# A change to a kernel

A Trainium2 kernel in raw Bass. Each change is traced through the code before it is run; then its result is given, and at the end why.

## The kernel

This version passes the check below. Parts that the changes do not touch are left out, as marked.

~~~python
import concourse.bass as bass
import numpy as np
from concourse import mybir
from contextlib import ExitStack
F32, F16, BF16, U32, I32 = (mybir.dt.float32, mybir.dt.float16, mybir.dt.bfloat16, mybir.dt.uint32,
                            mybir.dt.int32)
ALU = mybir.AluOpType
ACT = mybir.ActivationFunctionType
AX = mybir.AxisListType
class Count:
    def __init__(self, sem):
        self.sem, self.n = sem, 0
    def up(self, ins):
        ins.then_inc(self.sem, 1)
        self.n += 1
def build(nc, A, out):
    P = 128
    B, S, D = A["x"].shape
    KEYS = A["ctx_1024"].shape[1]
    TOKENS = B * S
    TILES = TOKENS // P
    E, _, F = A["L0_ffn_W1"].shape
    K = 2
    FC = F // P
    GT = 4
    GROUPS = TILES // GT
    EPS = 1e-5
    SCALE = float(D) ** -0.5
    CTX_TILES = B * KEYS // P
    REGION = TOKENS + P
    SLOT_TILES = K * TOKENS // P + E - 1
    SPARE = E - 1
    TRASH = (E + SPARE) * P
    PACK = 8
    PACKS = -(-SLOT_TILES // PACK)
    AHEAD = GROUPS // 2
    WHOLE = -(-(AHEAD * GT * K * P - E * (P - 1)) // P) // PACK * PACK
# ... lines 38 to 45 left out
    FIRST = 2 * GT
    assert GT * P == 2 * S and 2 * KEYS == P
    ctx = ExitStack()
    with ctx:
        def sb(name, shape, dt=F32):
            return ctx.enter_context(nc.sbuf_tensor(name, shape, dt))
        def signal(name):
            return ctx.enter_context(nc.semaphore(name))
        bank = [ctx.enter_context(nc.psum_tensor(f"bank{i}", [P, 512], F32)) for i in range(8)]
        slots = nc.dram_tensor("slot_rows", (E * REGION + SPARE * P, ROW), F16).ap()
        slot_words = slots.bitcast(U32)
        w2_sums = nc.dram_tensor("w2_sums", (2, E * D), F32).ap()
        answers = nc.dram_tensor("answers", (TRASH + K * TOKENS, D), F32).ap()
# ... lines 59 to 61 left out
        ans_v = answers[TRASH:, :].rearrange("(k g b p q) d -> k g p b (q d)", k=K, g=GROUPS, b=2, p=P)
# ... lines 63 to 66 left out
        ident = ident_wr[:, 0:P]
# ... lines 68 to 73 left out
        zero_rows = sb("zero_rows", [P, E + SPARE, ROW], F16)
        square_mask = [sb(f"square_mask{n}", [P, 2 * P + 1]) for n in range(2)]
        home_row = sb("home_row", [P, K, B, 2], U32)
# ... lines 77 to 84 left out
        x2 = sb("x2", [P, TILES, D + E])
# ... lines 86 to 103 left out
        sdT = [sb(f"sdT{n}", [c, P]) for n, c in enumerate((FIRST, TILES - FIRST))]
# ... lines 105 to 156 left out
        oh = sb("oh", [P, GROUPS, K, GT, E])
        mask = [sb(f"mask{n}", [P, GT * E], BF16) for n in range(2)]
        pick = sb("pick", [P, K, GT * E])
        pos = sb("pos", [P, 2, K, GT], U32)
        pay = [sb(f"pay{n}", [P, K, GT, ROW], F16) for n in range(2)]
# ... lines 162 to 164 left out
        gate = sb("gate", [P, K, TILES])
        shares = sb("shares", [P, K, GROUPS, GT, E])
# ... lines 167 to 173 left out
        ntri = sb("ntri", [P, E, E])
        ends_at = sb("ends_at", [P, RUNS])
        steps = sb("steps", [P, 2, RUNS])
        ended = sb("ended", [P, RUNS])
        added = sb("added", [P, 2, RUNS])
        place = sb("place", [P, 2, 2])
        row_tab = sb("row_tab", [1, SLOT_TILES], U32)
        packed = sb("packed", [1, PACKS], U32)
        tail = sb("tail", [1, E], U32)
        NX = 11
# ... lines 184 to 189 stand in the diff
        vo_all = vo[:, :, :].rearrange("p c d -> p (c d)")
        squares = vo_all[:, 0:2 * P + 1]
        s2, vv = ([sb(f"{name}_{n}", [P, 1]) for n in range(4)] for name in ("s2", "vv"))
        sd, rs = ([sb(f"{name}_{n}", [P, 2]) for n in range(4)] for name in ("sd", "rs"))
        u, ur = ([cxT[:, n * D:(n + 1) * D] for n in range(at, at + 3)] for at in (0, 3))
        rg = [sb(f"rg_{n}", [P, 1]) for n in range(4)]
        st2 = [sb(f"st2_{n}", [P, 6]) for n in range(4)]
        mv2 = [sb(f"mv2_{n}", [P, 2]) for n in range(4)]
        w_ = [cx[:, n, :] for n in range(3)]
        z = [vo_all[:, n * D:(n + 1) * D] for n in range(3, 3 + NZ)] + [cx[:, n, :] for n in range(3, 3 + NW - NZ)]
        w2_flat = w2f[:, :, :].rearrange("p c d -> p (c d)")
        HG = GROUPS // 2
        ya = [t[:, n * GT * D:(n + 1) * GT * D].rearrange("p (i d) -> p i d", i=GT)
              for t in (w1f, w2_flat) for n in range(GROUPS)]
        ya = [ya[K * g:K * g + K] for g in range(GROUPS)]
# ... lines 205 to 207 left out
        N_TAB = PACKS * PACK
        REGION_TILES = REGION // P
# ... lines 210 to 213 left out
        def repeat(row, n):
            return row.rearrange("p (a d) -> p a d", a=1).to_broadcast([1, n, row.shape[1]])
# ... lines 216 to 240 left out
        SHARE_AT = 16
        offsets_at = {SHARE_AT + 4 + 2 * g: g for g in range(2)}
        def offset_bank(g):
            if g < 2:
                return psX[g]
            return psH[(SLOT_TILES - 5 + g) % 3] if g < 5 else psY[(SLOT_TILES - 8 + g) % 3]
        def group_done(g):
            return (max(g + 1, AHEAD) * GT * K * P + E * (P - 1)) // P
# ... lines 249 to 254 left out
        def group(t, g):
            return t[:, g * GT:(g + 1) * GT, :]
        def by_place(i):
            return i % 2 * 2 + i // 2
        def per_key(t):
            return t.rearrange("p (i a) -> p i a", a=1).to_broadcast([P, GT, KEYS])
        base = bank[5][:, 64:64 + GT * E]
        rows_by = bank[5][:, 128:128 + (LEVELS - 1) * E]
        def pairs(t):
            return t.rearrange("p (b q) d -> p b q d", q=2)
        def as_row(ap, n):
            return ap.rearrange("p (a e) -> p a e", a=1).to_broadcast([ap.shape[0], n, ap.shape[1]])
        ld_wkq, ld_wv, ld_wo, ld_bq, ld_bvo, ld_br, ld_b1, ld_gb, ld_b2, ld_g2, ld_be2 = (
# ... lines 268 to 274 stand in the diff
            "ones_ready", "ident_ready", "zeros_ready", "constants"))
        PE_SETUP = ("wr_mean", "wkq", "ctxT0", "key_col", "wo", "keys0", "key_bias0", "ctxT1", "sdT0", "wvo",
                    "values0", "key_bias1", "keys1", "gains", "sdT1", "values1", "values2")
        ACT_SETUP = ("ctxT0", "key_col", "wo", "keys0", "key_bias0", "sdT0", "ctxT1", "wvo", "vb", "values0",
                     "key_bias1", "keys1", "sdT1", "values1", "values2")
        p_setup, c_setup, c_exp, c_wrc, c_wkq, s_var1, s_guess1, s_sd, s_sel = (signal(n) for n in (
            "pe_setup", "act_setup", "exp_loaded", "wr_centred", "wkq_centred", "var1_eps", "rstd1_guess", "sd1",
            "bias_rows"))
        def from_pe(eng, step):
            eng.wait_ge(p_setup, PE_SETUP.index(step) + 1)
# ... lines 285 to 290 left out
        q_wkq = signal("chain_wkq")
        p_xT, s_xT, p_score, s_smax, s_prob, s_norm, p_pT, s_pT, p_attn, s_var, s_x2, s_guess2, s_xt, s_hi, s_lo, \
            s_mask, p_rank, s_pos, p_base = (signal(n) for n in (
                "pe_xT", "xT", "pe_score", "nmax", "exp", "normed", "pe_pT", "pT", "pe_attn", "var2", "x2",
                "rstd2_guess", "xt", "pay_hi", "pay_lo", "mask", "pe_rank", "pos", "pe_base"))
        s_copy = [signal(f"pay_copy{n}") for n in range(2)]
        s_sc = [signal(f"scatter{n}") for n in range(2)]
        q_stat, q_root1, q_root2, q_max, q_sum, q_top, q_pos, q_scale, q_tab, q_gate = (signal(n) for n in (
            "chain_stat", "chain_root1", "chain_root2", "chain_max", "chain_sum", "chain_top", "chain_pos",
            "chain_scale", "chain_tables", "chain_gate"))
        s_diff, s_gexp, s_gated, s_gate = (signal(n) for n in ("gate_diff", "gate_exp", "gates_in_rows", "gates"))
        s_diag, s_share, p_share, s_shareT, p_off = (signal(n) for n in (
            "be2_diag", "shares", "pe_shares", "sharesT", "pe_offsets"))
        s_gm, s_ss, s_ss3, p_tot, s_tot, s_scale, s_w1x = (signal(n) for n in (
            "gains", "square_sums", "gain_square", "pe_totals", "totals", "scale", "w1_less_last"))
        p_rows, s_rows_, st_sums, ld_off, s_c2, p_low, s_low = (signal(n) for n in (
            "pe_w2_rows", "w2_rows", "w2_sums", "ld_offset", "c2", "pe_low", "low_copied"))
        ld_mean = [signal(f"ld_mean{h}") for h in range(2)]
        s_w2c, s_w2h, s_w2l, s_w1h, s_w1l = (signal(n) for n in (
            "w2_centred", "w2_hi", "w2_lo", "w1_hi", "w1_lo"))
        s_tail, s_zero = signal("tails"), signal("zeroed")
        s_place, p_place, s_tab = (signal(n) for n in ("places", "pe_places", "tables"))
        p_h, s_rh, s_rl, p_y, s_hsum, s_s2, s_vv, s_std1, s_u, s_ur, s_st2, s_ag2, s_std2, s_w, \
            s_rs, s_z = (signal(n) for n in (
                "pe_h", "r_hi", "r_lo", "pe_y", "sum", "square_diag", "var1", "std1",
                "affine", "relu2", "stats2", "aggr2", "std2", "gained", "rstd", "z"))
        s_row = [signal(f"rows{n}") for n in range(NX)]
        s_ans = [signal(f"answer{n}") for n in range(NZ)]
        s_rg = signal("gate_over_sd")
        s_word = [signal(f"words{n}") for n in range(NS)]
        s_backs = [signal(f"back{n}") for n in range(3)]
        s_back_last = signal("back_last_second")
        s_back = [s_backs[max(g - GROUPS + 3, 0)] for g in range(GROUPS)]
        q_res, s_res, s_out = (signal(n) for n in ("chain_result", "result", "stored"))
        def scattered(n):
# ... lines 326 to 331 stand in the diff
                  6: {10: (12,), 11: (13,), 12: (14,), 13: (15,), 21: (16, 17, 18, 19)},
                  7: {1: (20,), 2: (21,), 3: (22,), 4: (23,), 5: (24,), 6: (25,), 7: (26,), 8: (27,), 10: (28,), 11: (29,),
                      12: (30,), 13: (31,)}}
        UP_LO = {7: {14: (3,)}, 8: {4: (4,), 6: (5,), 8: (6,), 10: (7,)}}
        DOWN_SQUARES = {1: (0, 1), 2: (2, 3)}
        UP_SQUARES_MID, UP_SQUARES = {4: (1,)}, {3: (0,), 4: (2, 3)}
# ... lines 338 to 344 stand in the diff
            eng.load(regs, packed[0:1, first:last])
            return [eng.snap(r, min_val=0, max_val=P * ((1 << (BITS * PACK)) - 1)) for r in regs]
        def column(eng, reg, j):
            return eng.snap((reg >> (BITS * (j % PACK))) & ((E - 1) * P), min_val=0, max_val=(E - 1) * P)
        @block.sync
        def sync(eng):
            for h in range(2):
                tiles = slice(h * CTX_TILES // 2, (h + 1) * CTX_TILES // 2)
                eng.dma_start(cx[:, tiles, :], ctx_in[:, tiles, :]).then_inc(ld_ctx[h], 16)
            eng.dma_start(bcol[:, 0:1], A["L0_xattn_bq"].rearrange("(p o) -> p o", o=1)).then_inc(ld_bq, 16)
            def tokens(g):
                eng.dma_start(x[:, g * GT:(g + 1) * GT, :].rearrange("p (b q) d -> p b (q d)", q=2),
                              x_in[:, 2 * g:2 * g + 2, :]).then_inc(ld_x[g], 16)
# ... lines 358 to 369 left out
                eng.dma_start(w1_last[e_], A["L0_ffn_W1"][e_, D - 1:D, :].to_broadcast([P, F])
                              ).then_inc(ld_w1[e_ // H], 16)
            eng.dma_start(b2row[:, :], flat("L0_ffn_b2").rearrange("(o n) -> o n", o=1)).then_inc(ld_b2, 16)
            eng.wait_ge(s_diag, 1)
            for n in range(2):
                for i in range(GT):
                    row = (n * GT + i) * E
                    eng.dma_start(be2_diag[row:row + E, i * D:(i + 1) * D], A["L0_ffn_be2"]).then_inc(ld_be2, 16)
            def rows_of(regs, table, first, least, most):
                n = min(len(regs), table.shape[1] - first)
# ... lines 380 to 395 stand in the diff
                    eng.wait_ge(s_tab, 1)
                    for n in range(2):
                        eng.wait_ge(s_sc[n], scattered(AHEAD - 2 + n))
                    for j in range(NX):
                        tile_rows(j)
                eng.wait_ge(s_lo, g + 1)
                eng.dma_start(pay[g % 2][:, 1, :, 0:2 * D], pay[g % 2][:, 0, :, 0:2 * D]).then_inc(s_copy[g % 2], 16)
                if g in (3, 4):
                    h = g - 3
                    eng.wait_ge(s_rows_, h + 1)
# ... lines 406 to 416 left out
                eng.dma_start(slots[E * REGION:, :].rearrange("(n p) r -> p n r", p=P), zero_rows[:, E:, :]
# ... lines 418 to 420 left out
            def answers_back(g):
                done = min(group_done(g), SLOT_TILES)
                for j in range(done - NZ, done):
                    eng.wait_ge(s_ans[j % NZ], answered(j))
                for k in range(K):
                    eng.dma_start(ya[g][k].rearrange("p (b q) d -> p b (q d)", q=2), ans_v[k, g]).then_inc(
                        s_back_last if g == GROUPS - 1 and k else s_back[g], 16)
            back_at = {}
            for g in range(GROUPS - 2):
                back_at[min(max(max(back_at, default=0) + 2, group_done(g) + NX + 8), SLOT_TILES - 1)] = g
            for j in range(NX, SLOT_TILES):
                if j == NX:
                    eng.wait_ge(s_tail, 1)
                    tails = rows_of(regs[0:E] if NX // E % 2 else regs[E:], tail[:, :], 0, 0, (E - 1) * REGION + TOKENS)
                    for e_ in range(E):
                        eng.dma_start(slots[bass.ds(tails[e_], P), :], zero_rows[:, e_, :]).then_inc(s_zero, 16)
                if j == WHOLE:
                    eng.wait_ge(s_zero, 16 * (E + 1))
                    for n in range(2):
# ... lines 440 to 447 stand in the diff
                eng.wait_ge(s_res, GROUPS + b)
                eng.dma_start(out_v[:, 2 * GROUPS - 2 + b:2 * GROUPS - 1 + b, :, :],
                              pairs(ya[GROUPS - 1][1])[:, b:b + 1, :, :]).then_inc(s_out, 16)
            eng.wait_ge(s_out, 16 * (GROUPS + 1))
        @block.gpsimd
        def gpsimd(eng):
            eng.memset(ones[:, :], 1.0).then_inc(s_ones, 1)
            eng.wait_ge(s_ones, 1)
            eng.affine_select(out=ident[:, :], in_=ones[:, :], compare_op=ALU.is_equal, fill=0.0, base=0,
                              pattern=[[-1, P]], channel_multiplier=1).then_inc(s_ident, 1)
# ... lines 458 to 473 left out
            eng.iota(home_row[:, :, :, :], [[TOKENS, K], [S, B], [1, 2]], base=TRASH, channel_multiplier=2)
# ... lines 475 to 487 left out
            eng.iota(region0[:, :], [[REGION, E]], base=0, channel_multiplier=0, allow_small_or_imprecise_dtypes=True)
# ... lines 489 to 498 left out
            eng.iota(zero_rows[:, :, 2 * D:].bitcast(U32)[:, :, 0], [[P, E + SPARE]], base=0, channel_multiplier=1)
# ... lines 500 to 516 left out
            def payload_out(g, k, i):
# ... lines 518 to 520 left out
                    eng.wait_ge(s_gated, g + 1)
                if i == 0 and k == 1:
                    eng.wait_ge(s_copy[g % 2], 16 * (g // 2 + 1))
                eng.indirect_dma_start(
                    slot_words, bass.IndirectOffsetOnAxis(ap=pos[:, g % 2, k, i:i + 1], axis=0),
                    pay[g % 2][:, k, i, :].bitcast(U32), None).then_inc(s_sc[g % 2], 16)
            for g in range(GROUPS):
                for k in range(K):
                    for i in range(GT):
                        if g < GROUPS - 1 or k == 0:
# ... lines 531 to 537 stand in the diff
                    z[j % NW], None).then_inc(s_ans[j % NZ], 16)
            regs = [eng.alloc_register(f"word_row{n}") for n in range(2 * E)]
            rows = []
            def words(j):
                if j == 0:
                    eng.wait_ge(s_tab, 1)
                    for n in range(2):
                        eng.wait_ge(s_sc[n], scattered(AHEAD - 2 + n))
                if j == WHOLE:
                    eng.wait_ge(s_tab, 2)
# ... lines 548 to 550 left out
                if j % E == 0:
                    half_regs = regs[j // E % 2 * E:(j // E % 2 + 1) * E]
                    table = row_tab[0:1, 0:WHOLE] if j < WHOLE else row_tab[0:1, :]
                    n = min(E, table.shape[1] - j)
                    eng.load(half_regs[0:n], table[:, j:j + n])
                    rows[:] = [eng.snap(r, min_val=0, max_val=E * REGION + (SPARE - 1) * P) for r in half_regs[0:n]]
                if j >= NW:
                    eng.wait_ge(s_ans[(j - NW) % NZ], answered(j - NW))
                eng.dma_start(words_of[:, j % NW, :], slot_words[bass.ds(rows[j % E], P), D:]).then_inc(s_word[j % NS], 16)
            for j in range(LEAD):
                words(j)
# ... lines 562 to 568 stand in the diff
        @block.tensor
        def tensor(eng):
            def mm(dst, lhsT, rhs, start=True, stop=True):
                return eng.matmul(dst, lhsT, rhs, start=start, stop=stop)
            def mm_beside(dst, lhsT, rhs, start=False):
                return eng.matmul(dst, lhsT, rhs, start=start, stop=False, skip_group_check=True)
            done = []
            def ctxT(h):
                eng.wait_ge(ld_ctx[h], 16)
                for c in range(4):
                    t = eng.transpose(bank[2 + h][:, c * P:(c + 1) * P], cx[:, h * 4 + c, :], ident[:, :])
                ends(p_setup, PE_SETUP, f"ctxT{h}", done, t)
            def keys(h):
                from_act(eng, "vb" if h else "ctxT0")
                to = bank[7 if h else 4][:, :]
                ends(p_setup, PE_SETUP, f"keys{h}", done, mm(to, wkq[:, :], cxT[:, h * 512:(h + 1) * 512]))
            def key_bias(h):
                from_act(eng, "ctxT1" if h else "key_col")
                ends(p_setup, PE_SETUP, f"key_bias{h}", done,
                     mm(bank[5][0:TILES, :], kb_col[:, :], cxT[:, h * 512:(h + 1) * 512]))
            def sd_rows(n):
                eng.wait_ge(s_sd, n + 1)
                tiles = slice(0, FIRST) if n == 0 else slice(FIRST, TILES)
                if n == 0:
                    from_act(eng, "ctxT0")
                c = tiles.stop - tiles.start
                ends(p_setup, PE_SETUP, f"sdT{n}", done,
                     eng.transpose(bank[2][0:c, 256:256 + P], dev1[:, tiles], ident[:, :]))
            def values(v):
                tiles = range(3 * v, min(3 * v + 3, CTX_TILES))
# ... lines 599 to 601 left out
                to = bank[7 if v == 1 else 6][:, 0:len(tiles) * (D + E)]
                mm(to, ones[0:1, :], repeat(vb_row[:, :], len(tiles)), stop=False)
                for c, n in enumerate(tiles):
                    t = mm(to[:, c * (D + E):(c + 1) * (D + E)], cxT[:, n * P:(n + 1) * P], wvo[:, :], False,
                           n == tiles[-1])
                ends(p_setup, PE_SETUP, f"values{v}", done, t)
            def xT_(g):
                eng.wait_ge(ld_x[g], 16)
                for i in range(GT):
                    t = eng.transpose(bank[0][:, i * P:(i + 1) * P], x[:, g * GT + i, :], ident[:, :])
                t.then_inc(p_xT, 1)
            def score_bias(g):
# ... lines 614 to 617 left out
                mm(bank[1][:, 0:GT * KEYS], sdT[n][:, :],
                   kb_tile[n][:, g * GT - first:(g + 1) * GT - first, :].rearrange("p i k -> p (i k)"), stop=False)
            def score_of(g, tiles):
                eng.wait_ge(s_xT, g + 1)
                for i in tiles:
                    b = 2 * g + i // 2
                    t = mm(bank[1][:, i * KEYS:(i + 1) * KEYS], xT[g % 2][:, i * P:(i + 1) * P],
                           kq[:, b * KEYS:(b + 1) * KEYS], False, i == GT - 1)
                if GT - 1 in tiles:
# ... lines 627 to 633 left out
            def keep(n):
                for _ in range(n):
                    mm(bank[2][:, 2 * P:], ones_b[:, 0:P], ones_b)
            def probT(g):
                eng.wait_ge(s_norm, g + 1)
                for q in range(2):
                    t = eng.transpose(bank[2][:, q * P:(q + 1) * P], prob[:, 2 * q:2 * q + 2, :].rearrange("p b k -> p (b k)"), ident[:, :])
                t.then_inc(p_pT, 1)
            def attend(g):
                eng.wait_ge(s_pT, g + 1)
                for i in range(GT):
                    b, q = i // 2, i % 2
                    rows = slice(b * KEYS, (b + 1) * KEYS)
                    t = mm_beside(attn(b, q), pT[rows, q, :], vo[rows, g, :])
# ... lines 648 to 675 left out
            def gains():
                eng.wait_ge(ld_gb, 32)
                from_act(eng, "values0")
                ends(p_setup, PE_SETUP, "gains", done,
                     eng.transpose(bank[6][:, 0:2 * NB], gb[:, :], ident[0:2 * NB, 0:2 * NB]))
            def totals():
# ... lines 682 to 684 left out
                mm(bank[6][:, 0:2 * FC + 1], ones[:, :], ss[:, :]).then_inc(p_tot, 1)
            def w_rows(h, part):
                first = h * H * FC
                if part == 0:
# ... lines 689 to 693 left out
                    mm(bank[6 + h][0:2, :], second[:, :], half(b2row, h), stop=False)
                for n in range(first + part * H * FC // 2, first + (part + 1) * H * FC // 2):
                    at_d = (n // FC) % H * D
                    t = mm(bank[6 + h][0:2, at_d:at_d + D], gm[:, n, :], w2f[:, n, :], False,
# ... lines 698 to 708 left out
            def up_low(n):
                to = low_to(n)
                eng.wait_ge(s_w1h, n + 1)
                mm(to, ident_sc[0], unit_in(w1f[:, :], n), stop=False)
                mm(to, minus16, unit(w1h, n), False).then_inc(p_low, 1)
            def down_low(n):
                to = low_to(UP_BY_PE + n)
                eng.wait_ge(s_w2h, n + 1)
                mm(to, ident_sc[1], unit_in(w2_flat, n), stop=False)
                mm(to, minus16, unit(w2h, n), False).then_inc(p_low, 1)
            def places(n):
# ... lines 720 to 724 left out
                to, c = place_bank(n), (WHOLE, N_TAB - WHOLE)[n]
                mm(to[0:1, 0:c], place[0:c, n, 0:1], ident[0:c, 0:c])
                mm(to[0:1, P:P + c // PACK], place[0:c, n, 1:2], digit_of[0:c, 0:c // PACK]).then_inc(p_place, 1)
            eng.wait_ge(s_ones, 1)
            eng.wait_ge(ld_wkq, 48)
            ends(p_setup, PE_SETUP, "wr_mean", done, mm(bank[6][:, 256:256 + E], ones[:, :], wr[:, :]))
            ends(p_setup, PE_SETUP, "wkq", done, mm(bank[0][:, 0:D], WK, WQ))
# ... lines 732 to 734 left out
            ends(p_setup, PE_SETUP, "key_col", done,
                 mm(bank[1][:, 0:TILES], WK, bcol[:, 0:1].to_broadcast([P, TILES])))
            eng.wait_ge(c_wrc, 1)
            eng.wait_ge(ld_wo, 16)
            ends(p_setup, PE_SETUP, "wo", done, mm(bank[6][:, 0:D + E], WO, ident_wr[:, :]))
# ... lines 740 to 747 left out
            mm(bank[7][:, 0:D + E], WV, woT[:, :])
            eng.wait_ge(ld_bvo, 32)
            mm(bank[7][0:1, 256:256 + D + E], bcol[:, 1:2], woT[:, :], stop=False)
            ends(p_setup, PE_SETUP, "wvo", done,
                 mm(bank[7][0:1, 256:256 + D + E], bcol[:, 2:3], ident_wr[:, :], start=False))
# ... lines 753 to 833 left out
            def up(j):
                hi, lo = (xsT[j % NX][:, n, :] for n in range(2))
                eng.wait_ge(s_row[j % NX], 16 * (j // NX + 1))
                for c in range(FC):
                    dst = psH[j % 3][:, c * P:(c + 1) * P]
                    wh, wl = (chunk(t, j, c) for t in (w1h, w1l))
                    mm(dst, wh, hi, True, False)
                    mm(dst, wh, lo, False, False)
                    t = mm(dst, wl, hi, False, True)
                t.then_inc(p_h, 1)
# ... lines 844 to 859 left out
            def chunk(t, j, c, n=P):
                return t[c][:, bass.ds(off[j], n)]
# ... lines 862 to 869 left out
            def shares_turned():
                eng.wait_ge(s_share, 1)
                for g in range(0, GROUPS, 2):
                    t = eng.transpose(psX[0][0:2 * GT * E, g // 2 * P:(g // 2 + 1) * P],
                                      shares[:, 0, g:g + 2, :, :].rearrange("p g i e -> p (g i e)"), ident[:, :])
                t.then_inc(p_share, 1)
            def offset_sums(g):
                if g == 0:
                    eng.wait_ge(ld_be2, 16 * 2 * GT)
                    eng.wait_ge(s_shareT, 1)
                elif 2 <= g < 5:
                    eng.wait_ge(s_rl, SLOT_TILES - 4 + g)
                elif g >= 5:
                    eng.wait_ge(s_u, SLOT_TILES - 7 + g)
                to = offset_bank(g)[:, :]
# ... lines 885 to 894 stand in the diff
            for j in range(2):
                addresses(j)
                up(j)
            eng.wait_ge(s_tab, 2)
            regs += pack_regs(eng, W_PACKS, PACKS)
            eng.wait_ge(s_low, UP_BY_PE + DOWN_BY_PE)
            eng.wait_ge(s_w2l, E - DOWN_BY_PE)
            eng.wait_ge(s_tail, 1)
            for p in range(SLOT_TILES):
                down_hi(p)
                if p + 2 < SLOT_TILES:
                    addresses(p + 2)
                if p + 2 < SLOT_TILES:
# ... lines 908 to 911 left out
                if p in offsets_at:
                    offset_sums(offsets_at[p])
# ... lines 914 to 916 left out
        def scalar(eng):
# ... lines 918 to 932 left out
            def values(v):
                tiles = slice(3 * v, min(3 * v + 3, CTX_TILES))
                n = tiles.stop - tiles.start
                setup(f"values{v}", vo[:, tiles, :],
# ... lines 937 to 940 left out
            def root1_guess(n):
                tiles = slice(0, FIRST) if n == 0 else slice(FIRST, TILES)
                eng.wait_ge(s_var1, n + 1)
                root_guess(ve1[:, tiles], y1[:, tiles], s_guess1)
# ... lines 945 to 950 left out
            def probs(g):
                eng.wait_ge(s_smax, g + 1)
                for i in range(GT):
                    n, to = g * GT + i, by_place(i)
                    t = eng.activation(ex[:, to, :], bank[1][:, i * KEYS:(i + 1) * KEYS], ACT.Exp, bias=nmax[:, i:i + 1],
                                       scale=rstd1[:, n:n + 1], accum_out=psum_[:, to:to + 1])
# ... lines 957 to 960 left out
            def x2_copy(g):
                eng.wait_ge(p_attn, g + 1)
                for b in range(2):
                    t = copy(x2[:, g * GT + 2 * b:g * GT + 2 * b + 2, :],
                             bank[3 + b][:, 0:2 * (D + E)].rearrange("p (q d) -> p q d", q=2))
                t.then_inc(s_x2, 1)
            def xt_(g):
                eng.wait_ge(q_root2, 7 * (g + 1))
                for i in range(GT):
                    t = eng.activation(xt[:, i, :], x2[:, g * GT + i, 0:D], ACT.Identity, bias=nmr2[:, i:i + 1],
# ... lines 971 to 998 left out
            def scaled_ident():
                eng.wait_ge(s_const, 1)
                for n in range(2):
                    eng.activation(ident_sc[n], ident[:, :], ACT.Copy, scale=sc[:, n:n + 1])
# ... lines 1003 to 1110 left out
                eng.activation(vv[j % 4][:, :], s2[j % 4][:, :], ACT.Relu).then_inc(s_vv, 1)
            def std1(j):
                eng.wait_ge(s_vv, j + 1)
                eng.activation(sd1(j), vv[j % 4][:, :], ACT.Sqrt, bias=epsS[:, 0:1], scale=1.0 / F
                               ).then_inc(s_std1, 1)
            def relu2(j):
                eng.wait_ge(s_u, j + 1)
                eng.activation(ur[j % 3], u[j % 3], ACT.Relu).then_inc(s_ur, 1)
            def std2(j):
                eng.wait_ge(s_ag2, j + 1)
# ... lines 1121 to 1127 stand in the diff
                eng.wait_ge(s_rg, j + 1)
                eng.activation(z[j % NW], w_[j % 3], ACT.Copy, scale=rg[j % 4][:, :]).then_inc(s_z, 1)
            w_down_low(0)
            w_down(4)
            w_down_low(1)
            w_down(5)
            w_down(6)
            w_down(7)
            w_down_low(2)
            w_down_low(3)
# ... lines 1138 to 1140 left out
            for p in range(SLOT_TILES + LAG2):
                if 0 < p and p + 1 < SLOT_TILES:
                    relu1(p + 1)
                if 0 <= p - 5 < SLOT_TILES - 4:
                    scaled(p - 5)
                if 0 <= p - 4 < SLOT_TILES:
                    gate_share(p - 4)
                if 0 <= p - 2 < SLOT_TILES:
                    relu2(p - 2)
                if 0 <= p - 3 < SLOT_TILES:
                    std2(p - 3)
                if 0 <= p - 1 < SLOT_TILES:
                    clipped(p - 1)
                if p < SLOT_TILES:
                    sum_(p)
                if p - 4 >= SLOT_TILES - 4:
                    scaled(p - 4)
                if 0 <= p - 1 < SLOT_TILES:
# ... lines 1159 to 1161 left out
            for g in range(GROUPS - 1):
                eng.wait_ge(s_res, g + 1)
                eng.dma_start(out_v[:, 2 * g:2 * g + 2, :, :], pairs(ya[g][1])).then_inc(s_out, 16)
        @block.vector
        def vector(eng):
            stat, root1, root2, smx, sums, tops, poss, scl, tabs, gat = (Count(q) for q in (
                q_stat, q_root1, q_root2, q_max, q_sum, q_top, q_pos, q_scale, q_tab, q_gate))
            def wkq_centred():
                wkq_ = Count(q_wkq)
                from_pe(eng, "wr_mean")
                eng.scalar_tensor_tensor(out=ident_wr[:, D:], in0=bank[6][:, 256:256 + E], scalar=-1.0 / D, in1=wr[:, :],
                                         op0=ALU.mult, op1=ALU.add).then_inc(c_wrc, 1)
# ... lines 1174 to 1180 left out
            def stats1(g):
                eng.wait_ge(ld_x[g], 16)
# ... lines 1183 to 1186 left out
            def newton(k, v, y_, yy, vyy, z, r):
# ... lines 1188 to 1192 left out
                return eng.scalar_tensor_tensor(out=z if k == 2 else r, in0=vyy, scalar=1.5, in1=a, op0=ALU.add,
                                                op1=ALU.mult)
            def var1_(n):
                tiles = slice(0, FIRST) if n == 0 else slice(FIRST, TILES)
                eng.wait_ge(q_stat, stat.n)
                eng.tensor_tensor(apart[:, tiles], st1a[:, tiles, 1], st1a[:, tiles, 4], ALU.subtract)
                stat.up(eng.scalar_tensor_tensor(out=within[:, tiles], in0=st1a[:, tiles, 2], scalar=D * EPS,
                                                 in1=st1a[:, tiles, 5], op0=ALU.add, op1=ALU.add))
                eng.wait_ge(q_stat, stat.n)
                stat.up(eng.scalar_tensor_tensor(out=apart2[:, tiles], in0=apart[:, tiles], scalar=0.25,
                                                 in1=apart[:, tiles], op0=ALU.mult, op1=ALU.mult))
                eng.wait_ge(q_stat, stat.n)
                eng.scalar_tensor_tensor(out=ve1[:, tiles], in0=within[:, tiles], scalar=1.0 / D, in1=apart2[:, tiles],
                                         op0=ALU.mult, op1=ALU.add).then_inc(s_var1, 1)
            def root1_(n):
                tiles = slice(0, FIRST) if n == 0 else slice(FIRST, TILES)
                v, y_, yy, vyy, z, r = (t[:, tiles] for t in (ve1, y1, yy1, vyy1, z1, rstd1))
# ... lines 1210 to 1216 left out
                eng.tensor_tensor(dev1[:, tiles], v, r, ALU.mult).then_inc(s_sd, 1)
                root1.up(eng.tensor_scalar(nrstd1[:, tiles], r, -1.0, None, ALU.mult))
# ... lines 1219 to 1228 left out
            def normed(g):
                eng.wait_ge(s_prob, g + 1)
                sums.up(eng.reciprocal(rsum[:, :], psum_[:, :]))
                eng.wait_ge(q_sum, sums.n)
                eng.tensor_tensor(prob[:, :, :], ex[:, :, :], per_key(rsum[:, :]), ALU.mult).then_inc(s_norm, 1)
            def stats2(g, scores=None):
# ... lines 1235 to 1237 left out
                for i in range(GT):
                    t = eng.bn_stats(st[:, i, :], x2[:, g * GT + i, 0:D])
# ... lines 1240 to 1249 left out
                eng.tensor_scalar(ve2[:, :], mv[:, :, 1], EPS, None, ALU.add).then_inc(s_var, 1)
# ... lines 1251 to 1261 left out
            def logits(g):
                eng.wait_ge(q_root2, root2.n)
                tops.up(eng.tensor_tensor(lg0[:, :, :], group(x2, g)[:, :, D:],
                                          rstd2[:, :].rearrange("p (i a) -> p i a", a=1).to_broadcast([P, GT, E]),
                                          ALU.mult))
            def logits_bias(g):
                eng.wait_ge(q_top, tops.n)
                tops.up(eng.tensor_tensor(lg[:, :, :], lg0[:, :, :],
                                          brow[:, :].rearrange("p (a e) -> p a e", a=1).to_broadcast([P, GT, E]), ALU.add))
# ... lines 1271 to 1287 left out
            def top_hot(g):
                eng.wait_ge(q_top, tops.n)
                for k in range(K):
# ... lines 1291 to 1293 left out
            def top_mask(g):
                eng.wait_ge(q_top, tops.n)
                eng.tensor_tensor(mask[g % 2][:, :].rearrange("p (i e) -> p i e", i=GT), oh[:, g, 0, :, :],
                                  oh[:, g, 1, :, :], ALU.add).then_inc(s_mask, 1)
            def picked(g):
                eng.wait_ge(p_rank, g + 1)
                poss.up(eng.tensor_tensor(pick[:, :, :], oh[:, g, :, :, :].rearrange("p k i e -> p k (i e)"),
                                          base.rearrange("p (a n) -> p a n", a=1).to_broadcast([P, K, GT * E]), ALU.mult))
            def pos_(g):
                eng.wait_ge(q_pos, poss.n)
                with nc.allow_low_precision(reason="one whole number under 2 ** 24 among zeros"):
                    eng.tensor_reduce(pos[:, g % 2, :, :], pick[:, :, :].rearrange("p k (i e) -> p k i e", i=GT), AX.X,
                                      ALU.add).then_inc(s_pos, 1)
# ... lines 1307 to 1315 left out
            def weight_scale(k):
# ... lines 1317 to 1322 left out
                if k == 0:
                    scl.up(eng.tensor_reduce(squared[:, :], bank[6][:, 0:2 * FC].rearrange("p (n c) -> p n c", c=FC), AX.X,
                                             ALU.add))
# ... lines 1326 to 1363 left out
            def whole_tiles():
                eng.tensor_reduce(digit_of[:, :], digits[:, :, :], AX.X, ALU.add)
                eng.wait_ge(p_base, AHEAD)
                tabs.up(eng.tensor_copy(cnti[:, 0:E], rows_by[:, 0:E]))
            def whole_places(k):
# ... lines 1369 to 1377 left out
                if k == 3:
                    tabs.up(eng.tensor_reduce(ends_at[:, 0:E], ntri[:, :, :], AX.X, ALU.add))
# ... lines 1380 to 1383 left out
                if k == 6:
                    eng.tensor_reduce(place[:, 0, :], added[:, :, 0:E], AX.X, ALU.add).then_inc(s_place, 1)
            def words(n):
                first, last = ((0, WHOLE), (WHOLE, SLOT_TILES))[n]
# ... lines 1388 to 1390 left out
                eng.scalar_tensor_tensor(out=row_tab[:, first:last], in0=place_bank(n)[0:1, 0:last - first],
                                         scalar=float(P), in1=slot_at[:, first:last], op0=ALU.mult, op1=ALU.add
                                         ).then_inc(s_tab, 1)
            def counts():
                eng.wait_ge(p_base, GROUPS)
                tabs.up(eng.tensor_scalar(cnti[:, :], rows_by, float(P - 1), None, ALU.add))
# ... lines 1397 to 1399 left out
            def rest_places(k):
# ... lines 1401 to 1406 left out
                if k == 2:
                    tabs.up(eng.tensor_tensor(of_two[:, :], level[:, 0:n - 1], level[:, 1:n], ALU.add))
                if k == 3:
                    eng.tensor_tensor(steps[:, 0, :], level[:, 1:1 + RUNS], level[:, E:], ALU.subtract)
                    tabs.up(eng.tensor_tensor(of_four[:, :], of_two[:, 0:n - 3], of_two[:, 2:n - 1], ALU.add))
                if k == 4:
                    eng.tensor_tensor(ends_at[:, :], of_four[:, 1:1 + RUNS], of_four[:, 5:5 + RUNS], ALU.add)
                    tabs.up(eng.tensor_tensor(steps[:, 0, :], steps[:, 0, :], region_step[:, :], ALU.add))
                if k == 5:
                    eng.tensor_scalar(steps[:, 0, RUNS - 1:], level[:, n - 1:], -1.0, float(REGION_TILES), ALU.mult, ALU.add)
# ... lines 1417 to 1419 left out
                if k == 7:
                    eng.tensor_reduce(place[:, 1, :], added[:, :, :], AX.X, ALU.add).then_inc(s_place, 1)
            def gate_diff(g):
                eng.wait_ge(q_top, tops.n)
                tiles = slice(g * GT, (g + 1) * GT)
                eng.tensor_tensor(gd[:, tiles], top[:, tiles, 1], top[:, tiles, 0], ALU.subtract).then_inc(s_diff, 1)
            def gate_rows(g, k):
                tiles = slice(g * GT, (g + 1) * GT)
                to = [pay[g % 2][:, k, :, 2 * D + 2:2 * D + 4].bitcast(F32)[:, :, 0] for k in range(K)]
                if k == 0:
                    eng.wait_ge(s_gexp, g + 1)
                    gat.up(eng.tensor_scalar(gs[:, tiles], ge_[:, tiles], 1.0, None, ALU.add))
                    return
                eng.wait_ge(q_gate, gat.n)
                if k == 1:
                    gat.up(eng.reciprocal(to[0], gs[:, tiles]))
                if k == 2:
                    eng.tensor_tensor(to[1], ge_[:, tiles], to[0], ALU.mult).then_inc(s_gated, 1)
# ... lines 1438 to 1441 left out
            def shares_():
                eng.wait_ge(s_gate, 1)
                for k in range(K):
# ... lines 1445 to 1448 left out
            def shares_added():
                first, second_ = (shares[:, k, :, :, :].rearrange("p g i e -> p g (i e)") for k in range(K))
                eng.wait_ge(q_gate, gat.n)
                eng.tensor_tensor(first, first, second_, ALU.add).then_inc(s_share, 1)
# ... lines 1453 to 1553 left out
            def square_sums(j):
                eng.wait_ge(s_hsum, j + 1)
                eng.tensor_tensor_reduce(squares[:, :], psY[j % 3][:, D:D + 2 * P + 1], square_mask[j % 2][:, :], 1.0, 0.0,
                                         ALU.mult, ALU.add, s2[j % 4][:, :]).then_inc(s_s2, 1)
            def columns(j):
                off[j] = column(eng, regs[j // PACK], j)
                for t in (c2, g2):
                    eng.lower_ap(t[:, bass.ds(off[j], D)])
            def affine(j):
                eng.wait_ge(s_rs, rooted(j + LAG1))
                eng.scalar_tensor_tensor(out=u[j % 3], in0=psY[j % 3][:, 0:D], scalar=rs1(j),
                                         in1=c2[:, bass.ds(off[j], D)], op0=ALU.mult, op1=ALU.add).then_inc(s_u, 1)
# ... lines 1566 to 1570 left out
                eng.bn_aggr(mv2[j % 4][:, :], st2[j % 4][:, :]).then_inc(s_ag2, 1)
            def gained(j):
                eng.wait_ge(s_ag2, j + 1)
                if j + LAG2 - 1 >= SLOT_TILES:
                    eng.wait_ge(s_z, j - 2)
                eng.scalar_tensor_tensor(out=w_[j % 3], in0=ur[j % 3], scalar=mv2[j % 4][:, 0:1],
                                         in1=g2[:, bass.ds(off[j], D)], op0=ALU.subtract, op1=ALU.mult).then_inc(s_w, 1)
            def roots(p):
                if p - LAG1 < SLOT_TILES:
                    eng.wait_ge(s_std1, p - LAG1 + 1)
# ... lines 1581 to 1587 stand in the diff
                    eng.wait_ge(s_tab, 2)
                    regs = pack_regs(eng, 0, PACKS)
                    shares_()
                if p == 1:
                    shares_added()
                if 0 <= p - 2 < SLOT_TILES:
                    columns(p - 2)
                if p >= LAG1:
                    roots(p)
                if 0 <= p - 3 < SLOT_TILES:
                    bstats2(p - 3)
                if 0 <= p - 2 < SLOT_TILES:
                    affine(p - 2)
                if 0 <= p - 3 < SLOT_TILES:
                    aggr2(p - 3)
                if 0 <= p - 1 < SLOT_TILES:
# ... lines 1604 to 1611 stand in the diff
                eng.wait_ge(p_off, g + 1)
                loaded(g, 0 if g == GROUPS - 1 else 1)
                with_sums = offset_bank(g)[:, :].rearrange("p (i d) -> p i d", i=GT)
                if g < 2:
                    eng.wait_ge(q_res, at[g])
                    with_sums = group(x2, g)[:, :, 0:D]
# ... lines 1618 to 1647 stand in the diff
                with_second(GROUPS - 1, slice(2 * b, 2 * b + 2))
_INS = ["x", "ctx_1024", "L0_xattn_Wk", "L0_xattn_Wv", "L0_xattn_bv", "L0_xattn_Wq", "L0_xattn_bq",
        "L0_xattn_Wo", "L0_xattn_bo", "L0_ffn_Wr", "L0_ffn_br", "L0_ffn_W1", "L0_ffn_b1", "L0_ffn_g1",
        "L0_ffn_be1", "L0_ffn_W2", "L0_ffn_b2", "L0_ffn_g2", "L0_ffn_be2"]
def kernel(**inputs):
    import concourse.bacc as bacc
    from concourse.bass_utils import run_bass_kernel_spmd
    nc = bacc.Bacc("TRN2", target_bir_lowering=False, num_devices=1)
    arrays, args = {}, {}
    for name in _INS:
# ... lines 1658 to 1665 left out
~~~

## The check

Each version is built for the chip and then run in the instruction-level simulator with its race detector on. The run must end, and the outputs must be finite and agree with the reference within bounds. A version can fail by a data race, a semaphore race, a deadlock, NaN or inf, wrong values, a read of memory that it has not written, or a refusal by the build. The simulator fills memory that was never written with NaN and refuses most reads of bytes that still belong to an earlier tile. The race detector takes semaphore waits and drains, with what follows from them, as order. Queue order serves between TensorE's matmuls and transposes, except in the row-tile case below; on another engine it does not order a compute instruction's write after an earlier compute instruction's read, whatever the distance. It also counts as data races, when nothing orders them, two engines on one PSUM bank and 32-partition quadrant, reads included; two matmuls from different row tiles of one tiling mode into one bank and quadrant; and two Pool instructions in which different Q7 cores both read or both write the same 16 partitions, the cores being counted from each operand's start partition. A wait on an engine's compute instruction covers its earlier compute instructions. Most reads of SBUF or PSUM bytes last written under another tensor's name are refused, padding included.

## Change 1, to the kernel above

~~~diff
--- before.py
+++ after.py
@@ -184,6 +184,7 @@
         NZ = 5
         xsT = [kb_room[:, n * P:(n + 1) * P].bitcast(F16).rearrange("p (h t) -> p h t", h=2) for n in range(NX)]
         NW, NS, LEAD = 2 * NZ, 8, 2
+        LATE, BEHIND = SLOT_TILES - 17, 8
         words_of = sb("words_of", [P, NW, 2], U32)
         hl = [kq[:, n * F:(n + 1) * F].bitcast(F16) for n in range(2)] + [sb("hl2", [P, 2 * F], F16)[:, :]]
         hl = [t.rearrange("p (c n t) -> p c n t", c=FC, n=2) for t in hl]
@@ -268,7 +269,7 @@
             signal("ld_" + n) for n in (
                 "wkq", "wv", "wo", "bq", "bvo", "br", "b1", "gb", "b2", "g2", "be2"))
         ld_ctx = [signal(f"ld_ctx{h}") for h in range(2)]
-        ld_x = [signal(f"ld_x{g}") for g in range(GROUPS)]
+        ld_x = [signal(f"ld_x{g}_late_words{g}") for g in range(GROUPS)]
         ld_w1 = [signal(f"ld_w1_{h}") for h in range(2)]
         ld_w2 = [signal(f"ld_w2_{h}") for h in range(2)]
         s_ones, s_ident, s_zeros, s_const = (signal(n) for n in (
@@ -326,6 +327,11 @@
             return 16 * K * GT * (n // 2 + 1)
         def answered(j):
             return 16 * (j // NZ + 1)
+        def words_landed(eng, j):
+            if j < LATE:
+                eng.wait_ge(s_word[j % NS], 16 * (j // NS + 1))
+            else:
+                eng.wait_ge(ld_x[(j - LATE) % GROUPS], 16 * ((j - LATE) // GROUPS + 2))
         LESS_LAST = {2: {2: (0,), 16: (1,), 17: (2,), 21: (3,)}, 3: {3: (4,), 5: (5,), 7: (6,), 9: (7,)}}
         CENTRE = {5: {10: (0,), 11: (1,), 12: (2,), 13: (3,), 14: (4,), 15: (5,), 17: (6,), 18: (7,), 19: (8,), 20: (9,),
                       21: (10, 11)},
@@ -338,7 +344,6 @@
         UP_HI = {5: (0, 1, 2), 6: (3, 4, 5, 6)}
         DOWN_HI = {7: (1, 2, 3)}
         UP_BY_PE, DOWN_BY_PE = 3, 4
-        FIRST_BY_PE = (2, 3, 4)
         block = ctx.enter_context(nc.Block())
         def pack_regs(eng, first, last):
             regs = [eng.alloc_register(f"pack{q}") for q in range(first, last)]
@@ -380,16 +385,23 @@
                 eng.load(regs[0:n], table[0:1, first:first + n])
                 return [eng.snap(r, min_val=least, max_val=most) for r in regs[0:n]]
             regs = [eng.alloc_register(f"row{n}") for n in range(2 * E)]
-            rows = []
+            place_of = {}
             def tile_rows(j):
                 if j >= NX:
                     eng.wait_ge(p_h, j - NX + 1)
                 if j % E == 0:
                     half_regs = regs[j // E % 2 * E:(j // E % 2 + 1) * E]
                     table = row_tab[:, 0:WHOLE] if j < WHOLE else row_tab[:, :]
-                    rows[:] = rows_of(half_regs, table, j, 0, E * REGION + (SPARE - 1) * P)
-                here = bass.ds(rows[j % E], P)
+                    rows = rows_of(half_regs, table, j, 0, E * REGION + (SPARE - 1) * P)
+                    place_of.update({j + n: row for n, row in enumerate(rows)})
+                here = bass.ds(place_of[j], P)
                 eng.dma_start_transpose(xsT[j % NX], slots[here, 0:2 * D]).then_inc(s_row[j % NX], 16)
+            def late_words(j):
+                eng.wait_ge(s_ans[(j - NW) % NZ], answered(j - NW))
+                if j >= LATE + GROUPS:
+                    eng.wait_ge(s_rg, j - GROUPS + 1)
+                eng.dma_start(words_of[:, j % NW, :], slot_words[bass.ds(place_of[j], P), D:]
+                              ).then_inc(ld_x[(j - LATE) % GROUPS], 16)
             for g in range(GROUPS):
                 if g == GROUPS - 1:
                     eng.wait_ge(p_score, GROUPS)
@@ -440,8 +452,12 @@
                         eng.wait_ge(s_sc[n], scattered(GROUPS - 2 + n))
                     eng.wait_ge(s_tab, 2)
                 tile_rows(j)
+                if j - BEHIND >= LATE:
+                    late_words(j - BEHIND)
                 if j in back_at:
                     answers_back(back_at[j])
+            for j in range(SLOT_TILES - BEHIND, SLOT_TILES):
+                late_words(j)
             for g in range(GROUPS - 2, GROUPS):
                 answers_back(g)
             for b in range(2):
@@ -531,7 +547,7 @@
                             payload_out(g, k, i)
             def answer(j):
                 eng.wait_ge(s_z, j + 1)
-                if j + NZ >= SLOT_TILES:
+                if j + NZ >= LATE:
                     eng.wait_ge(s_ans[j % NZ], answered(j - NZ))
                 eng.indirect_dma_start(
                     answers, bass.IndirectOffsetOnAxis(ap=words_of[:, j % NW, 0:1], axis=0),
@@ -562,7 +578,7 @@
             for p in range(SLOT_TILES + 4):
                 if 0 <= p - 4 < SLOT_TILES:
                     answer(p - 4)
-                if p + LEAD < SLOT_TILES:
+                if p + LEAD < LATE:
                     words(p + LEAD)
                 if p % 3 == 2 and p // 3 < GT:
                     payload_out(GROUPS - 1, 1, p // 3)
@@ -885,10 +901,7 @@
                 of = slice(g % 2 * GT * E, (g % 2 + 1) * GT * E)
                 t = mm(to, partsT[of, g // 2 * P:(g // 2 + 1) * P], be2_diag[of, :], True, g < 2)
                 if g >= 2:
-                    t = mm(to, ident[:, :], group(x2, g)[:, :, 0:D], False, g not in FIRST_BY_PE)
-                if g in FIRST_BY_PE:
-                    eng.wait_ge(s_back[g], 16 * K * (GROUPS - 2))
-                    t = mm(to, ident[:, :], ya[g][0], False, True)
+                    t = mm(to, ident[:, :], group(x2, g)[:, :, 0:D], False, True)
                 t.then_inc(p_off, 1)
             eng.wait_ge(s_low, UP_BY_PE)
             eng.wait_ge(s_w1l, E - UP_BY_PE)
@@ -1121,7 +1134,7 @@
                 eng.activation(sd2(j), mv2[j % 4][:, 1:2], ACT.Sqrt, bias=epsS[:, 1:2]).then_inc(s_std2, 1)
             def gate_share(j):
                 eng.wait_ge(s_rs, rooted(j + LAG2))
-                eng.wait_ge(s_word[j % NS], 16 * (j // NS + 1))
+                words_landed(eng, j)
                 eng.activation(rg[j % 4][:, :], rs2(j), ACT.Copy, scale=words_of[:, j % NW, 1:2].bitcast(F32)
                                ).then_inc(s_rg, 1)
             def scaled(j):
@@ -1581,7 +1594,16 @@
                 else:
                     eng.wait_ge(s_std2, p - LAG2 + 1)
                 eng.reciprocal(rs[p % 4][:, :], sd[p % 4][:, :]).then_inc(s_rs, 1)
+            res = Count(q_res)
+            at = {}
+            def with_x(g):
+                eng.wait_ge(p_off, g + 1)
+                xg = group(x2, g)[:, :, 0:D]
+                res.up(eng.tensor_tensor(xg, offset_bank(g)[:, :].rearrange("p (i d) -> p i d", i=GT), xg, ALU.add))
+                at[g] = res.n
             for p in range(SLOT_TILES + LAG2):
+                if p - 3 in offsets_at:
+                    with_x(offsets_at[p - 3])
                 if p < SLOT_TILES:
                     r_lo(p)
                 if p == 0:
@@ -1604,8 +1626,6 @@
                     square_sums(p - 1)
                 if 0 <= p - 3 < SLOT_TILES:
                     gained(p - 3)
-            res = Count(q_res)
-            at = {}
             def loaded(g, k):
                 eng.wait_ge(s_back[g], 16 * (K * (GROUPS - 2) if g < GROUPS - 2 else k + 1))
             def with_first(g):
@@ -1618,30 +1638,15 @@
                 res.up(eng.tensor_tensor(ya[g][0], with_sums, ya[g][0], ALU.add))
                 at[g] = res.n
             def with_second(g, tiles):
-                if g in FIRST_BY_PE:
-                    eng.wait_ge(p_off, g + 1)
-                    loaded(g, 1)
-                    sums = offset_bank(g)[:, :].rearrange("p (i d) -> p i d", i=GT)
-                else:
-                    eng.wait_ge(q_res, at[g])
-                    if g == GROUPS - 1:
-                        eng.wait_ge(s_back_last, 16)
-                    sums = ya[g][0]
-                eng.tensor_tensor(ya[g][1][:, tiles, :], sums[:, tiles, :], ya[g][1][:, tiles, :], ALU.add
+                eng.wait_ge(q_res, at[g])
+                if g == GROUPS - 1:
+                    eng.wait_ge(s_back_last, 16)
+                eng.tensor_tensor(ya[g][1][:, tiles, :], ya[g][0][:, tiles, :], ya[g][1][:, tiles, :], ALU.add
                                   ).then_inc(s_res, 1)
-            def with_x(g):
-                eng.wait_ge(p_off, g + 1)
-                xg = group(x2, g)[:, :, 0:D]
-                res.up(eng.tensor_tensor(xg, offset_bank(g)[:, :].rearrange("p (i d) -> p i d", i=GT), xg, ALU.add))
-                at[g] = res.n
-            with_x(0)
-            with_x(1)
             with_first(0)
             for g in range(GROUPS - 2):
-                if g < GROUPS - 3 and g + 1 not in FIRST_BY_PE:
-                    with_first(g + 1)
+                with_first(g + 1)
                 with_second(g, slice(0, GT))
-            with_first(GROUPS - 2)
             with_second(GROUPS - 2, slice(0, GT))
             with_first(GROUPS - 1)
             for b in range(2):
~~~

### Trace

1. Hunks in diff order.
- `LATE, BEHIND` added.
- `ld_x[g]` renamed; the count of semaphores is unchanged.
- `words_landed` chooses `s_word` or `ld_x`.
- `FIRST_BY_PE` removed.
- Sync: `rows` becomes `place_of`; `late_words(j)` writes `words_of[:, j % NW]` from `slot_words`, waits `s_ans` and `s_rg`, increments `ld_x`; it is called 8 tiles behind and after the loop.
- Pool: the `s_ans` wait in `answer` starts at `j + NZ >= LATE`, and `words` stops at LATE.
- PE: `offset_sums` loses the `ya[g][0]` matmul and its `s_back` wait.
- ACT: `gate_share` calls `words_landed`.
- DVE: `with_x` moves into the loop; `with_first` and `with_second` serve all groups.

2. Constants. `GT * P == 2 * S` gives S = 256. `h * 4 + c` over two halves gives 8 context tiles; KEYS = 64, so B = 16, TOKENS = 4096, TILES = 32, GROUPS = 8. E is not printed as a number; `of_four[:, 1:]` plus `of_four[:, 5:]` spans eight levels, so E = 8. SLOT_TILES = 64 + 7 = 71, AHEAD = 4, WHOLE = 24, LATE = 54, NX = 11, NZ = 5, NW = 10, NS = 8. Late tiles are 54 to 70.

3. Counts of `ld_x`. `tokens(g)` adds 16 once. Tile 54 raises `ld_x[0]` to 32, tile 62 to 48, tile 70 to 64. The wait is `16 * ((j - LATE) // GROUPS + 2)`: 32, 48, 64. Tile 61 uses `ld_x[7]`, wait 32. They match.

4. Can two DMAs in flight share one `ld_x`? The Trainium skill's DMA page warns that a later DMA's early increments can fill an earlier wait. `late_words(62)` waits `s_rg >= 55`, so `gate_share(54)` has run, and that came after its wait for 32. `late_words(70)` waits 63, covering `gate_share(62)`. For 54 to 61 the previous users are the waits for 16 on PE and DVE. The `s_ans` wait for answer 44 or later follows from `s_z`, then ACT and all the setup before it. Each wait has one increment that can meet it.

5. `s_ans` on Pool. Before the cut, `words(p + 2)` waits answer p-8, which protects answer p-3, five tiles later. The last call is p = 51: `words(53)` waits answer 43, then `answer(48)`. `answer(49)` is the first without it, and 49 + 5 >= 54 brings in the explicit wait. No gap at the handover.

6. `s_ans` on sync. `late_words(54)` waits `s_ans[4] >= 16 * 9 = 144` for answer 44. Answer 49 on that semaphore is issued only after 144 is reached, so its partial increments cannot meet the wait. For tile 70 it is answer 60; answer 65 waits for 60 itself. Closed.

7. Buffer reuse. Tile j overwrites `words_of` slot j % 10 last used by j-10: the indirect DMA read its column 0, and `gate_share(j-10)` its column 1. The awaited answer is complete, and it was issued after `s_z`, hence after `s_rg`. `z[j % NW]` had its reuse ordered through the words DMA; is that lost? `late_words(j)` waits the same answer j-10, `gate_share(j)` waits `ld_x`, and ACT reaches `scaled(j)` later. In the last four tiles `scaled(p - 4)` still stands after `gate_share(p - 4)`. Kept. Pool reads the offset of tile j after `s_z`, which follows ACT's wait on `ld_x`.

8. Are the registers behind `place_of` still intact eight tiles later? The halves alternate per 8 tiles. At j = 62, `late_words(54)` uses half 6 % 2 = 0 while tile 62 uses half 1. At j = 63 it is tile 55, still half 0. At j = 64 half 0 is reloaded, and `late_words(56)` uses half 1. After the loop tile 63 is in half 1, and 64 to 70 in half 0, loaded with n = 7. The tails load at j = 11 takes `regs[0:E]`, reloaded at 16, long before 54. Each is used before it is overwritten.

9. DRAM reads. Sync waited at j == WHOLE on `s_zero`, on `s_sc` for groups 6 and 7, and on `s_tab`. All rows have landed before tile 62. The slice is the same shape as Pool's: `bass.ds(..., P)` with maximum E*REGION + (SPARE-1)*P stays within the rows. U32 to U32 has no cast, so the sync queue is legal. Two transposing streams corrupt each other, but a plain DMA beside a transpose needs nothing, by the DMA page.

10. Is there a cycle through sync? `group_done` is 39 for groups 0 to 3, 47 for 4, 55 for 5, 63 for 6. `back_at` is 58, 60, 62, 64, 66, 70. At 62: transpose 62 needs `p_h >= 52`, then `late_words(54)` needs answer 44, before ACT needs word 54 at p = 58. At 70: `late_words(62)` needs answer 52 and rg 55, then `answers_back(5)` needs answers 50 to 54; words 54 to 62 are already issued, as are all rows to 70. After the loop `late_words(63)` needs answer 53 and rg 56; `late_words(70)` needs answer 60 and rg 63. `answers_back(6)` follows all of them. Every dependency points to an earlier tile.

11. `with_x` in the loop. `offsets_at = {20: 0, 22: 1}`, so DVE runs it at p = 23 and 25. PE issues `offset_sums(0)` at its p = 20. DVE has then completed p = 22, including the r_lo that PE needs at 20. The ACT copy behind `s_shareT` is among omitted lines; PE must pass p = 20 to issue `up(23)`, which ACT needs for `relu1(23)` at p = 22, so that copy stands no later than ACT p = 22 and needs no DVE work past 22. The same gap holds for group 1. No cycle.

12. Bank and data for `with_x`. Earlier the sums sat in `psX[0]` and `psX[1]` until the tail, so nothing writes those banks meanwhile; reading sooner meets no writer, since `p_off` follows the matmul. `offset_sums(1)` writes the other bank. The write to `x2` groups 0 and 1 comes after all readers: PE reads `group(x2, g)` only for g >= 2, and the routing readers on ACT and DVE are behind PE's chain. Out and in1 are the same elements. `with_first(0)` waits `q_res` at `at[0]` = 1.

13. PE sums. For g = 2, 3, 4 the flags are start with stop False, then False with stop True: a closed group. Banks are psH[2], psH[0], psH[1]; groups 5 to 7 use psY[2], psY[0], psY[1]. All distinct, and the waits on `s_rl` and `s_u` stay. The removed `s_back` wait guarded only the removed read of `ya`.

14. DVE tail. `with_first` runs 0, then 1 to 6 in the loop, then 7: each once. `loaded(g, 1)` for g < 6 waits 16 * 12, the sum of six groups by two DMAs; g = 6 waits 32, g = 7 waits 16 with `s_back_last` for the second. `with_second` waits `q_res` at `at[g]` before reading `ya[g][0]`. `s_res` reaches 7 + 2 = 9; sync waits 8 and 9, ACT waits 1 to 7. The same terms are added, x2 plus offset plus both answers, only in another fp32 order.

15. Weighing. The riskiest new access is the sync queue's write of `words_of` with a reused `ld_x`. It is closed by `eng.wait_ge(s_ans[(j - NW) % NZ], answered(j - NW))` and `eng.wait_ge(s_rg, j - GROUPS + 1)`, with the Pool threshold moved to LATE. No fault was found; the forecast is that the version passes.

Verdict before the run: it passes the check (chance of passing: 88 in 100).

### Result

The version passed the check. It also gave the right result on a Trainium2 chip.

## Why change 1 passed

A near version failed with a semaphore race:

~~~text
SemaphoreRace: Pool (I-2023) increments semaphore 238:answer4 from 144 to 160 and is not ordered after SP (I-11994)'s wait for it >= 144, which can be met by Pool (I-1971) (incremented it to 144) and also by this update: on hardware the wait may pass after either.
~~~

From that version to this one:

~~~diff
--- before.py
+++ after.py
@@ -548,5 +548,5 @@
             def answer(j):
                 eng.wait_ge(s_z, j + 1)
-                if j + NZ >= SLOT_TILES:
+                if j + NZ >= LATE:
                     eng.wait_ge(s_ans[j % NZ], answered(j - NZ))
                 eng.indirect_dma_start(
~~~

The easiest break is the move of late word loads to the sync queue. `late_words(54)` waits `s_ans[4]` for `answered(44)`, 16 * 9 = 144, before overwriting the slot that answer 44 reads. Answer 49 raises the same semaphore to 160.

In the starting kernel Pool ran `words(54)`, with its wait for answer 44, at p = 52, one trip before `answer(49)`. The change ends those Pool calls at `words(53)`, so `if j + NZ >= LATE:` must restore the wait. `answer(49)` is the first to meet it, and 144 is reached before answer 49 is issued.

The near version had `if j + NZ >= SLOT_TILES:`, true only from j = 66. Answer 49 then ran without that wait. The message names exactly this: Pool's increment of `answer4` from 144 to 160, against SP's wait for 144. The values fix the pairing: on `s_ans[4]` only answer 44 makes 144 and only answer 49 makes 160.

The rule comes from the message and from the DMA page: two DMAs in flight on one semaphore can fill each other's count. By that page the near version could let SP overwrite `words_of` before answer 44 has fully landed; that version on a chip: not run.

Reuse of `ld_x` is held by `eng.wait_ge(s_rg, j - GROUPS + 1)`: tile 62 waits for 55.

The trace in hindsight. The forecast was right. Steps 5 and 6 decided it: step 5 found the explicit Pool wait taking over at `answer(49)`, since 49 + 5 = 54, and step 6 gave 144 for answer 44 on `s_ans[4]`, the very values in the near version's message. Step 4 covered the other shared semaphore with 55 and 63. Step 11 placed the ACT copy behind `s_shareT` among omitted lines, and step 12 took the other readers of `x2` groups 0 and 1, and any other writer of `psX`, from lines not fully printed; the pass agrees with both in the simulator, and the chip run gave the right result.

To carry over. When a wait moves with its DMA from one queue to another, check whether the old queue also relied on it to hold back its next DMA on the same semaphore, and find the first index at which a replacement wait must begin.
